# A change to a kernel

A Trainium2 kernel in raw Bass. Each change is traced through the code before it is run; then its result is given, and at the end why.

## The inputs

From the reference program:

~~~python
kernel_name = 'mk_vit_tower_cls_d2_tok_img768_r4_ee7c51'
~~~

The reference program's inputs, by name, type and shape:

~~~text
x: float32 [32, 3, 96, 96]
cls_tok: float32 [1, 1, 192]
L0_tok_ln_weight: float32 [3840]
L0_tok_ln_bias: float32 [3840]
L0_tok_proj_weight: float32 [192, 3840]
L0_tok_proj_bias: float32 [192]
L0_attn_W_qkv: float32 [192, 576]
L0_attn_b_qkv: float32 [576]
L0_ffn_ln1_g: float32 [192]
L0_ffn_ln1_b: float32 [192]
L0_ffn_qkv_w: float32 [192, 576]
L0_ffn_qkv_b: float32 [576]
L0_ffn_proj_w: float32 [192, 192]
L0_ffn_proj_b: float32 [192]
L0_ffn_ln2_g: float32 [192]
L0_ffn_ln2_b: float32 [192]
L0_ffn_gate_w: float32 [192, 8]
L0_ffn_w1: float32 [8, 192, 768]
L0_ffn_b1: float32 [8, 768]
L0_ffn_w2: float32 [8, 768, 192]
L0_ffn_b2: float32 [8, 192]
L1_attn_norm_scale: float32 [192]
L1_attn_norm_bias: float32 [192]
L1_attn_W_attn: float32 [192, 576]
L1_attn_b_attn: float32 [576]
L1_attn_W_proj: float32 [192, 192]
L1_attn_b_proj: float32 [192]
L1_attn_sinks: float32 [12]
L1_attn_rezero: float32 [1]
L1_ffn_Ws: float32 [192, 8]
L1_ffn_bs: float32 [8]
L1_ffn_W1: float32 [8, 192, 768]
L1_ffn_b1: float32 [8, 768]
L1_ffn_W2: float32 [8, 768, 192]
L1_ffn_b2: float32 [8, 192]
~~~

## The kernel

This version passes the check below. Parts that the changes do not touch are left out, as marked.

~~~python
from contextlib import ExitStack
import numpy as np
import concourse.bass as bass
from concourse import mybir
F32 = mybir.dt.float32
BF16 = mybir.dt.bfloat16
I32 = mybir.dt.int32
ALU = mybir.AluOpType
ACT = mybir.ActivationFunctionType
AX = mybir.AxisListType
B, C, IMG, PATCH = 32, 3, 96, 16
D = 192
N = (IMG // PATCH) ** 2 + 1
T = B * N
R = 3 * N
TILES = -(-T // R)
TAIL = T - (TILES - 1) * R
PAIRS = (TILES - 1) // 2
KD = 96
# ... lines 20 to 25 stand in the diff
HALO = PATCH + 2
SPOTS = [(i, j) for i in range(HALO) for j in range(HALO)
         if not (i in (0, HALO - 1) and j in (0, HALO - 1))]
# ... lines 29 to 34 left out
CHUNKS = [range(a, min(a + CHUNK, TILES)) for a in range(0, TILES, CHUNK)]
BLK = 128
PICKS = (2, 1)
# ... lines 38 to 44 stand in the diff
    def __init__(self, whole):
        self.whole, self.at = whole, 0
    def take(self, shape):
        n = int(np.prod(shape[1:]))
        flat = self.whole[0:shape[0], self.at:self.at + n]
        self.at += n
        assert self.at <= self.whole.shape[1]
        names = "abc"[:len(shape) - 1]
        return flat.rearrange(f"p ({' '.join(names)}) -> p {' '.join(names)}", **dict(zip(names, shape[1:])))
def build(nc, a, out):
    with ExitStack() as ctx:
        def sb(name, shape, dt=F32):
            return ctx.enter_context(nc.sbuf_tensor(name, shape, dt))
        def pb(name, shape, dt=F32):
            return ctx.enter_context(nc.psum_tensor(name, shape, dt))
# ... lines 60 to 69 stand in the diff
        count = w2_room.take([R, KT])
        rootcount = w2_room.take([R, KT])
        w1 = sb("w1", [128, 2, EXPERTS, FF])
# ... lines 73 to 83 left out
        bv_a = sb("bv_a", [R, D])
        ropecos = sb("ropecos", [R, HD])
        ropesin = sb("ropesin", [R, HD])
        W = []
        for l in range(2):
# ... lines 89 to 101 stand in the diff
        xall = sb("xall", [R, TILES, D])
# ... lines 103 to 115 stand in the diff
        gatesT = sb("gatesT", [EXPERTS, T])
        valid = sb("valid", [R, TILES])
        below = sb("below", [R, R])
# ... lines 119 to 121 left out
        keep = sb("keep", [R, TILES, EXPERTS])
        nfill = sb("nfill", [R, EXPERTS, FILLS])
        nblocks = sb("nblocks", [R, EXPERTS])
        before = sb("before", [R, EXPERTS, EXPERTS])
# ... lines 126 to 130 left out
        pos = sb("pos", [R, TILES, EXPERTS])
        picked = sb("picked", [R, TILES, EXPERTS])
        slotf = sb("slotf", [R, 2, TILES])
        slot = sb("slot", [R, 2, TILES], I32)
        weight = sb("weight", [R, 2, TILES])
# ... lines 136 to 144 stand in the diff
        zin = [w2_room.take([R, KT]) for _ in range(2)]
        yT = [w2_room.take([TP, TC, R]) for _ in range(2)]
        small = slots("small", [R, 16])
        stats = slots("stats", [R, 6])
# ... lines 149 to 187 stand in the diff
                  "y_evac h_done", f"_m{l}") for l in range(2)]
        w_in = [sem(f"w_in_{l}") for l in range(2)]
        xb_in = [sem(f"xb_in_{l}") for l in range(2)]
        y_stored = [sem(f"y_stored_{l}") for l in range(2)]
        back_in = [sem(f"back_in_{t}") for t in range(TILES)]
        zero_set, zero_filled = sem("zero_set"), sem("zero_filled")
        dve_step = sem("dve_step")
        pool_step = sem("pool_step")
        out_done = sem("out_done")
# ... lines 197 to 202 left out
        def hrow(t, n):
            return tile_of(h, t, n)
# ... lines 205 to 208 left out
        class Steps:
# ... lines 210 to 216 left out
            def did(self, ins):
                ins.then_inc(self.s, 1)
                self.n += 1
                return self.n
            def after(self, n):
                v = self.base + n
                self.eng.wait_ge(self.s, v if self.i is None else self.i * self.per + v)
        def two(buf, bank, parts, n):
            return buf[0:parts, bank, 0:2 * R].rearrange("p (c n) -> p c n", c=2)[:, :, 0:n]
        def bias_bank(k):
            return [ps[0][:, 0], ps[0][:, 1], ps[1][:, 0], ps[1][:, 1], pm[0][:, 0], pm[0][:, 1]][k]
        def gatesT_bank(k):
# ... lines 229 to 237 stand in the diff
        tok_loads += [(rootcount[:], a["c_rootcount"].partition_broadcast(R)), (ident[:], a["c_ident"]),
# ... lines 239 to 256 stand in the diff
                       (blockno[:], a["c_blockno"])]
        TOK_IN, REST_IN = 16 * len(tok_loads), 16 * len(rest_loads)
        @block.sync
        def _(sp):
            for dst, src in tok_loads:
                sp.dma_start(dst, src).then_inc(tok_in, 16)
            for dst, src in rest_loads:
                sp.dma_start(dst, src).then_inc(rest_in, 16)
# ... lines 265 to 271 stand in the diff
                                 ).then_inc(w_in[l], 16)
                sp.dma_start(w1[KD:KD + 1, 0], a[f"b1_{l}"]).then_inc(w_in[l], 16)
            def load_w2(l):
# ... lines 275 to 277 left out
            def load_block(l, b):
                at = slice(b * BLK, (b + 1) * BLK) if isinstance(b, int) else bass.ds(b * BLK, BLK)
                if not isinstance(b, int) or b:
                    sp.wait_ge(M[l]["x_turned"], b)
                sp.dma_start(xb[:], xs[l][at, :]).then_inc(xb_in[l], 16)
            def store_block(l, b):
                at = slice(b * BLK, (b + 1) * BLK) if isinstance(b, int) else bass.ds(b * BLK, BLK)
                sp.wait_ge(M[l]["y_evac"], Y_CREDIT + b + 1)
                sp.dma_start(ys[l][at, :], yb[:]).then_inc(y_stored[l], 16)
# ... lines 287 to 297 left out
            sp.wait_ge(tokrow_mm, 1)
# ... lines 299 to 310 left out
            sp.dma_start(out[full:T, :], h[0:TAIL, TILES - 1, :]).then_inc(out_done, 16)
            sp.wait_ge(out_done, 32)
        @block.scalar
        def _(act):
            def copy(dst, src):
                return nc.scalar.activation(dst, src, ACT.Copy)
            def affine(dst, src, gain, shift, n):
                for c in range(2):
                    last = nc.scalar.activation(dst[:, c, 0:n], src[:, c, 0:n], ACT.Identity,
                                                bias=shift[:, c:c + 1], scale=gain[:, c:c + 1])
# ... lines 321 to 330 left out
            def decay_attention(tiles):
                for p, t, n, _ in tiles:
                    act.wait_ge(A["turned"], t + 1)
                    copy(xnT[p][:, :, 0:n], two(pm[p], 0, KD, n)).then_inc(A["xnT_done"], 1)
            def heads_attention(l, tiles):
                s, w = L, W[l]
                for p, t, n, k in tiles:
                    act.wait_ge(s["turned"], k + 1)
# ... lines 339 to 361 stand in the diff
                        last = affine(xnT[p], two(pm[p], 1, KD, n), gain2, shift2, n)
                    else:
                        last = copy(xnT[p][:, :, 0:n], two(pm[p], 1, KD, n))
                    last.then_inc(s["xnT2_done"], 1)
            def experts(l):
                m = M[l]
                act.wait_ge(m["gates_shifted"], 1)
                nc.scalar.activation(gates[:], gates[:], ACT.Exp).then_inc(m["gates_exp"], 1)
                with act.Fori(0, BLOCKS[l]) as b:
                    for half in range(2):
                        act.wait_ge(m["up_mm"], b * 2 + (half + 1))
# ... lines 373 to 384 left out
            act.dma_start(xin[0][0:TAIL], a["x"][(TILES - 1) * R:T, :]).then_inc(x_in[0], 16)
# ... lines 386 to 392 left out
                heads_attention(1, pair(i, 1))
            heads_attention(1, tail(1))
            experts(1)
# ... lines 396 to 410 stand in the diff
                for p, t, n, k in tiles:
                    pool.wait_ge(ready, k + 1)
                    nc.gpsimd.tensor_tensor(small[p][0:n, dst:dst + m], small[p][0:n, src:src + m],
                                            minushalf[0:n, 0:m], ALU.pow).then_inc(done, 1)
            def tokens(tiles):
# ... lines 416 to 418 left out
                                            ).then_inc(A["weighted"], 1)
                root(tiles, A["tok_var"], A["tok_root"], 8, 9)
                root(tiles, A["var_ready"], A["root_done"], 2, 4)
# ... lines 422 to 433 stand in the diff
                            last = nc.gpsimd.tensor_tensor(
                                rot2[p][0:n, :, c::2], qk[p][0:n, :, 1 - c::2],
                                ropesin[0:n, c::2].unsqueeze(1).to_broadcast((n, 2 * H, HD // 2)), ALU.mult)
                            last.then_inc(s["swapped"], 1)
                root(tiles, s["var_ready2"], s["root_done2"], 2, 4)
                if l == 0:
                    for p, t, n, k in tiles:
                        pool.wait_ge(s["y_done"], k + 1)
                        nc.gpsimd.tensor_tensor(hrow(t, n), hrow(t, n), x1[p][0:n], ALU.add
                                                ).then_inc(s["h_added"], 1)
                for p, t, n, k in tiles:
                    pool.wait_ge(s["normed2"], k + 1)
                    nc.gpsimd.tensor_copy(tile_of(xall, t, n), xn[p][0:n]).then_inc(s["kept"], 1)
            def experts(l):
                m = M[l]
                pool.wait_ge(m["slots_done"], 1)
                pool.wait_ge(zero_filled, 32)
                pool.wait_ge(L["kept"], (l + 1) * TILES)
                for t in range(TILES):
                    for j in range(PICKS[l]):
                        at = bass.IndirectOffsetOnAxis(ap=slot[0:rows(t), j, t:t + 1], axis=0)
                        nc.gpsimd.indirect_dma_start(out=xs[l], out_offset=at, in_=xall[0:rows(t), t, :],
                                                     in_offset=None).then_inc(m["scattered"], 16)
                pool.wait_ge(y_stored[l], 16 * (Y_CREDIT + BLOCKS[l]))
                for t in range(TILES):
                    for j in range(PICKS[l]):
                        at = bass.IndirectOffsetOnAxis(ap=slot[0:rows(t), j, t:t + 1], axis=0)
                        nc.gpsimd.indirect_dma_start(out=back[0:rows(t), j, t, :], out_offset=None, in_=ys[l],
                                                     in_offset=at).then_inc(back_in[t], 16)
# ... lines 463 to 473 left out
        def _(dve):
# ... lines 475 to 479 left out
            def row_stats(tiles, src, ready, stats_done, done):
                at = {}
# ... lines 482 to 503 left out
            def tokens(tiles, loads):
                at = {}
# ... lines 506 to 526 left out
            def decay_attention(tiles):
                normalise(tiles, from_h, xn, A["h0_done"], A["stats_done"], A["var_ready"], A["root_done"], A["normed"])
                for p, t, n, _ in tiles:
# ... lines 530 to 534 left out
                    V.tensor_tensor(v_a[p][0:n], pm[p][0:n, 1, 0:D], bv_a[0:n], ALU.add).then_inc(A["qkv_done"], 1)
                for p, t, n, _ in tiles:
                    dve.wait_ge(A["score_mm"], t + 1)
                    V.tensor_tensor(sT_a[p][0:n, 0:n], pm[p][0:n, 0, 0:n], decay[0:n, 0:n], ALU.mult
                                    ).then_inc(A["score_done"], 1)
                for p, t, n, _ in tiles:
                    dve.wait_ge(A["out_mm"], t + 1)
                    V.tensor_tensor(hrow(t, n), hrow(t, n), pm[p][0:n, 1, 0:D], ALU.add).then_inc(A["h1_done"], 1)
            def heads_attention(l, tiles):
                s, w = L, W[l]
                at = {}
                if l == 0:
                    at = row_stats(tiles, from_h, A["h1_done"], s["stats_done"], None)
                    for p, t, n, k in tiles:
                        st.after(at[p])
                        V.scalar_tensor_tensor(small[p][0:n, 3:4], small[p][0:n, 2:3], EPS, small[p][0:n, 1:2],
                                               ALU.mult, ALU.add).then_inc(s["var_ready"], 1)
                    for p, t, n, k in tiles:
                        dve.wait_ge(s["root_done"], k + 1)
                        V.tensor_scalar(xn[p][0:n], hrow(t, n), small[p][0:n, 0:1], small[p][0:n, 5:6],
                                        ALU.subtract, ALU.mult).then_inc(s["normed"], 1)
                        V.tensor_scalar(x1[p][0:n], hrow(t, n), small[p][0:n, 0:1], small[p][0:n, 4:5],
                                        ALU.subtract, ALU.mult).then_inc(s["x1_done"], 1)
                else:
                    normalise(tiles, from_h, xn, M[0]["h_done"], s["stats_done"], s["var_ready"], s["root_done"], s["normed"])
                for p, t, n, k in tiles:
                    dve.wait_ge(s["qkv_mm"], k + 1)
                    acc = pm[p][0:n, 0, 0:2 * D].rearrange("p (h d) -> p h d", d=HD)
# ... lines 563 to 568 stand in the diff
                if l == 1:
                    for p, t, n, k in tiles:
                        dve.wait_ge(s["qk_added"], t + 1)
# ... lines 572 to 574 left out
                    for p, t, n, k in tiles:
                        st.after(at[p])
                        dve.wait_ge(s["swapped"], t * 2 + 2)
                        V.tensor_tensor(qkpad[p][0:n, :, :, 0:HD].rearrange("p a h d -> p (a h) d"),
# ... lines 579 to 629 stand in the diff
                for p, t, n, k in tiles:
                    dve.wait_ge(s["logit_mm"], k + 1)
                    V.tensor_tensor(tile_of(logits, t, n), pm[p][0:n, 0, 0:EXPERTS], bs[0:n, l], ALU.add
                                    ).then_inc(s["logit_done"], 1)
                _, _, _, k = tiles[-1]
# ... lines 635 to 637 left out
            def choose(l):
                m = M[l]
                shape = (R, TILES, EXPERTS, EXPERTS)
                mine = logits[:].unsqueeze(3).to_broadcast(shape)
                other = logits[:].unsqueeze(2).to_broadcast(shape)
                dve.wait_ge(L["logit_done"], (l + 1) * TILES)
# ... lines 644 to 656 left out
                V.scalar_tensor_tensor(keep[:], rank[:], PICKS[l] - 0.5, valid[:].unsqueeze(2).to_broadcast(
                    (R, TILES, EXPERTS)), ALU.is_lt, ALU.mult).then_inc(m["keep_done"], 1)
# ... lines 659 to 716 left out
            def experts(l):
# ... lines 718 to 760 left out
                for t in range(TILES):
                    dve.wait_ge(back_in[t], backs[l])
                    n = rows(t)
                    for j in range(PICKS[l]):
                        ins = V.scalar_tensor_tensor(h[0:n, t, :], back[0:n, j, t, :], weight[0:n, j, t:t + 1],
# ... lines 766 to 771 left out
            V.memset(xbT[KD:KD + 1, 0], 1.0).then_inc(pads_set, 1)
            dve.wait_ge(tok_in, TOK_IN)
            at = {}
            for s in range(5):
                for c in range(TC):
# ... lines 777 to 780 left out
                    ins = V.scalar_tensor_tensor(etok[:, c], wsh[:, s, c], gsh[:, s, c:c + 1], etok[:, c],
# ... lines 782 to 786 left out
            dve.wait_ge(tokrow_mm, 1)
            V.tensor_tensor(tokrow[:], pm[0][0:1, 0, 0:D], tokbias[:], ALU.add).then_inc(tokrow_done, 1)
            dve.wait_ge(base_mm, 1)
            n = st.did(V.tensor_copy(base[:], pm[0][0:R, 1, 0:D]))
# ... lines 791 to 799 stand in the diff
                decay_attention(pair(i))
                heads_attention(0, pair(i))
                st.leave(PAIRS)
            tokens(tail(), PAIRS + 1)
# ... lines 804 to 813 stand in the diff
        def _(pe):
            def mm(dst, lhsT, rhs, first=True, last=True):
                return nc.tensor.matmul(dst, lhsT, rhs, start=first, stop=last, skip_group_check=True)
# ... lines 817 to 831 left out
            def turn_rows(tiles, bank, ready, done, src):
                for p, t, n, k in tiles:
                    pe.wait_ge(ready, k + 1)
                    for c in range(2):
                        last = turn(pm[p][0:KD, bank, c * R:c * R + n], src(p, n, c), n)
                    last.then_inc(done, 1)
            def half_rows(p, n, c):
                return xn[p][0:n, c * KD:(c + 1) * KD]
            def decay_attention(tiles):
                turn_rows(tiles, 0, A["normed"], A["turned"], half_rows)
                for p, t, n, _ in tiles:
                    pe.wait_ge(A["xnT_done"], t + 1)
# ... lines 844 to 849 left out
                    last.then_inc(A["qkv_mm"], 1)
                for p, t, n, _ in tiles:
                    pe.wait_ge(A["qkv_done"], t * 2 + 2)
                    for c in range(2):
                        last = mm(pm[p][0:n, 0, 0:n], qkT_a[p][:, 2 + c, 0:n], qkT_a[p][:, c, 0:n], c == 0, c == 1)
                    last.then_inc(A["score_mm"], 1)
# ... lines 856 to 869 stand in the diff
                for p, t, n, k in tiles:
                    pe.wait_ge(s["xnT_done"], k + 1)
# ... lines 872 to 875 left out
                    last.then_inc(s["qkv_mm"], 1)
                def turn_heads(p, n, which, bank):
                    src = qkpad[p][0:n, which].rearrange("p (c r) d -> p c (r d)", c=HC)
                    for c in range(HC):
                        last = turn(pm[p][:, bank, c * R:c * R + n], src[:, c], n)
                    return last
                for p, t, n, k in tiles:
                    pe.wait_ge(s["qk_done"], k + 1)
# ... lines 884 to 921 stand in the diff
                    pe.wait_ge(s["xnT2_done"], k + 1)
                    for c in range(2):
                        last = mm(pm[p][0:n, 0, 0:EXPERTS], xnT[p][:, c, 0:n], w["gate"][:, c], c == 0, c == 1)
                    last.then_inc(s["logit_mm"], 1)
            def experts(l):
# ... lines 927 to 929 left out
                for t in range(TILES - 1):
                    later = TILES - 1 - t
# ... lines 932 to 943 left out
                for t in range(TILES):
                    mm(bias_bank(t // 2)[0:rows(t), t % 2 * D:(t % 2 + 1) * D], gatesT[:, t * R:t * R + rows(t)],
                       W[l]["b2"][:]).then_inc(m["bias_mm"], 1)
                pe.wait_ge(m["bias_added"], TILES)
                pe.wait_ge(w_in[l], 16 * (3 + FB))
# ... lines 949 to 956 left out
                def up(b):
                    e = expert_of(b)
                    pe.wait_ge(m["xbT_done"], b * 2 + 2)
                    for half in range(2):
                        cols = slice(half * HALF, (half + 1) * HALF)
# ... lines 962 to 996 left out
            last.then_inc(tokrow_mm, 1)
            pe.wait_ge(tokrow_done, 1)
            mm(pm[0][0:R, 1, 0:D], roles[:, 0, :], tokrow[:], True, False)
            mm(pm[0][0:R, 1, 0:D], roles[:, 1, :], clsrow[:], False, True).then_inc(base_mm, 1)
# ... lines 1001 to 1007 stand in the diff
                heads_attention(0, pair(i))
            tokens(tail())
# ... lines 1010 to 1016 left out
def constants():
    i = np.arange(R)
    image, pos = i // N, i % N
    same = image[:, None] == image[None, :]
# ... lines 1021 to 1028 stand in the diff
    sin = np.repeat(np.sin(ang), 2, axis=1).astype(np.float32)
    sin[:, 0::2] *= -1
    cnt = np.zeros((C, len(SPOTS)), np.float32)
# ... lines 1032 to 1034 left out
    cnt = cnt.reshape(-1)
    roles = np.stack([pos != 0, pos == 0])[None].astype(np.float32)
    n = np.arange(EXPERTS)
# ... lines 1038 to 1044 stand in the diff
        "c_fills": (BLK * np.arange(FILLS)).astype(np.float32),
        "c_blockno": np.arange(max(BLOCKS)).astype(np.float32)[None],
        "c_earlier": (n[None, :] < n[:, None]).astype(np.float32),
# ... lines 1048 to 1057 left out
def laid_out(x):
# ... lines 1059 to 1067 left out
    def by_spot(v):
        padded = np.concatenate([v, np.zeros_like(v[:1])])
        got = padded[src]
# ... lines 1071 to 1076 stand in the diff
        "bsh": by_spot(f["L0_tok_ln_bias"]), "tok_bias": f["L0_tok_proj_bias"].reshape(1, D),
        "L0_attn_W_qkv": f["L0_attn_W_qkv"],
# ... lines 1079 to 1091 stand in the diff
        a[f"b1_{l}"] = b1.reshape(1, EXPERTS, FF)
    return a
def kernel(**inputs):
# ... lines 1095 to 1104 left out
~~~

## The check

Each version is built for the chip and then run in the instruction-level simulator with its race detector on. The run must end, and the outputs must be finite and agree with the reference within bounds. A version can fail by a data race, a semaphore race, a deadlock, NaN or inf, wrong values, a read of memory that it has not written, or a refusal by the build. The simulator fills memory that was never written with NaN and refuses most reads of bytes that still belong to an earlier tile.

## Change 1, to the kernel above

~~~diff
--- before.py
+++ after.py
@@ -20,6 +20,9 @@
 H, HD = 12, 16
 HP = 32
 HC = H * HP // 128
+QUADS = 128 // HP
+SINK_ROW = HD + 4
+K1 = R + 1
 EXPERTS, FF = 8, 768
 FB = FF // 128
 SHIFTS = ((0, 0), (0, -1), (0, 1), (-1, 0), (1, 0))
@@ -38,7 +41,7 @@
 BLOCKS = [(k * T - EXPERTS) // BLK + EXPERTS for k in PICKS]
 FILLS = -(-T // BLK)
 HALF = FF // 2
-PER_PASS = (12, 14)
+PER_PASS = (12, 8)
 def rows(t):
     return TAIL if t == TILES - 1 else R
 class Room:
@@ -60,10 +63,10 @@
         def sem(name):
             return ctx.enter_context(nc.semaphore(name))
         ident = sb("ident", [128, 128])
-        identb = sb("identb", [R, R], BF16)
-        blockmask = sb("blockmask", [R, 3, R], BF16)
-        causal_q = sb("causal_q", [R, 3, R], BF16)
-        causal_k = sb("causal_k", [R, 3, R], BF16)
+        identb = sb("identb", [K1, K1], BF16)
+        causal_q = sb("causal_q", [K1, QUADS, K1], BF16)
+        causal_k = sb("causal_k", [K1, QUADS, R], BF16)
+        spread = sb("spread", [128, 128])
         decay = sb("decay", [R, R])
         w2 = sb("w2", [128, FB, EXPERTS, D])
         w2_room = Room(w2[:].rearrange("p b e n -> p (b e n)"))
@@ -89,13 +92,13 @@
             W.append(dict(
                 qkv=sb(f"qkv{l}", [KD, 2, 3 * D]), bqkv=sb(f"bqkv{l}", [R, 3 * D]),
                 gain=sb(f"gain{l}", [KD, 2]), shift=sb(f"shift{l}", [KD, 2]),
-                proj=sb(f"proj{l}", [KD, 2, D]), bproj=sb(f"bproj{l}", [R, D]),
+                proj=sb(f"proj{l}", [128, HC, D]),
                 gate=sb(f"gate{l}", [KD, 2, EXPERTS]),
                 b2=sb(f"b2_{l}", [EXPERTS, D]),
             ))
         gain2 = sb("gain2", [KD, 2])
         shift2 = sb("shift2", [KD, 2])
-        sinks = sb("sinks", [R, H])
+        sinks = sb("sinks", [128, HC])
         rezero = sb("rezero", [R, 1])
         bs = sb("bs", [R, 2, EXPERTS])
         h = sb("h", [R, TILES, D])
@@ -103,13 +106,13 @@
         logits = sb("logits", [R, TILES, EXPERTS])
         gates = sb("gates", [R, TILES, EXPERTS])
         earlier = sb("earlier", [R, EXPERTS, EXPERTS])
-        e_store = sb("e_store", [128, 2 * 4 * HC * R])
+        e_store = sb("e_store", [128, 2 * H * R])
         e_room, other = Room(e_store[:]), Room(e_store[:])
-        e = [e_room.take([R, 4, HC, R]) for _ in range(2)]
+        e = [e_room.take([K1, HC, QUADS, R]) for _ in range(2)]
+        masks = Room(e_store[:]).take([K1, 2, K1])
         hb = other.take([BLK, FF])
         cmp = other.take([R, TILES, EXPERTS, EXPERTS])
         cmq = other.take([R, TILES, EXPERTS, EXPERTS])
-        masks = cmp.rearrange("r t e f -> r (t e f)")[:, 0:3 * R].rearrange("r (k n) -> r k n", k=3)
         rank = sb("rank", [R, TILES, EXPERTS])
         top = sb("top", [R, TILES])
         gsum = sb("gsum", [R, TILES])
@@ -136,9 +139,11 @@
         back = Room(w2_room.whole).take([R, 2, TILES, D])
         xb = sb("xb", [BLK, D])
         xbT = sb("xbT", [KD + 1, 2, BLK])
-        hbT = sb("hbT", [128, FB, BLK])
-        yb = sb("yb", [BLK, D])
-        zeros = sb("zeros", [BLK, D])
+        scratch = [sb(f"scratch_{p}", [128, 3 * 2 * D]) for p in range(2)]
+        rooms0, rooms1 = [Room(x[:]) for x in scratch], [Room(x[:]) for x in scratch]
+        room = Room(scratch[0][:])
+        hbT = room.take([128, FB, BLK])
+        yb = room.take([BLK, D])
         def slots(name, shape, dt=F32):
             return [sb(f"{name}_{p}", shape, dt) for p in range(2)]
         xin = [w2_room.take([R, KT]) for _ in range(2)]
@@ -149,39 +154,36 @@
         minushalf = sb("minushalf", [R, 2])
         xn = slots("xn", [R, D])
         xnT = slots("xnT", [KD, 2, R])
-        qkT_a = slots("qkT_a", [KD, 4, R])
-        v_a = slots("v_a", [R, D])
-        sT_a = slots("sT_a", [R, R])
+        qkT_a = [x.take([KD, 4, R]) for x in rooms0]
+        v_a = [x.take([R, D]) for x in rooms0]
+        sT_a = [x.take([R, R]) for x in rooms0]
         x1 = slots("x1", [R, D])
-        x1b = slots("x1b", [R, D])
-        qk = slots("qk", [R, 2 * H, HD])
-        rot = slots("rot", [R, 2 * H, HD])
-        rot2 = slots("rot2", [R, 2 * H, HD])
+        qk = [x.take([R, 2 * H, HD]) for x in rooms1]
+        rot = [x.take([R, 2 * H, HD]) for x in rooms1]
+        rot2 = [x.take([R, 2 * H, HD]) for x in rooms1]
         qkpad = slots("qkpad", [R, 2, H, HP])
-        vone = slots("vone", [R, H, HD + 1])
-        kT = slots("kT", [128, HC, R])
+        vone = slots("vone", [K1, H, HP])
+        kT = slots("kT", [128, HC, K1])
         qT = slots("qT", [128, HC, R])
-        qTm = slots("qTm", [128, HC, R])
-        negmax = slots("negmax", [R, H])
-        den = slots("den", [R, H])
-        o = slots("o", [R, H, HD])
-        oT = slots("oT", [KD, 2, R])
+        kTd = slots("kTd", [128, HC, QUADS, K1])
+        qTd = slots("qTd", [128, HC, QUADS, R])
+        oTs = qT
+        oT = kT
         ps = [pb(f"ps{i}", [128, 2, 512]) for i in range(2)]
         pm = [pb(f"pm{i}", [128, 2, 512]) for i in range(2)]
         tok_in = sem("tok_in")
         rest_in = sem("rest_in")
         etok_done = sem("etok_done")
-        tokrow_mm, tokrow_done, base_mm, base_done = (sem(x) for x in
-                                                      ("tokrow_mm", "tokrow_done", "base_mm", "base_done"))
+        tokrow_mm, tokrow_done, base_mm = (sem(x) for x in ("tokrow_mm", "tokrow_done", "base_mm"))
         pads_set, masks_cast = sem("pads_set"), sem("masks_cast")
         x_in = [sem(f"x_in{p}") for p in range(2)]
         def sems(names, tag=""):
             return {n: sem(n + tag) for n in names.split()}
         A = sems("centred weighted squared tok_var tok_root stats_done var_ready root_done tok_turned tok_evac_act tok_evac_dve tok_mm h0_done normed turned "
                  "xnT_done qkv_mm qkv_done score_mm score_done out_mm h1_done", "_a")
-        L = sems("stats_done stats_done2 var_ready root_done var_ready2 root_done2 normed turned xnT_done qkv_mm qk_added swapped qk_done v_done qk_turned kT_done qT_done "
-                  "score_mm max_done negmax_done sink_exp q_turned qTm_done scoreT_mm exp_done pv_mm o_done "
-                  "o_turned oT_done proj_mm x1_done x1b_done y_done normed2 turned2 xnT2_done logit_mm logit_done "
+        L = sems("stats_done stats_done2 var_ready root_done var_ready2 root_done2 normed turned xnT_done qkv_mm qk_added swapped qk_done v_done qk_turned kTd_act kTd_dve qT_done kT_done "
+                  "score_mm max_done q_turned qTd_act qTd_dve scoreT_mm exp_done pv_mm oTs_done "
+                  "sums_mm oT_done proj_mm x1_done y_done normed2 turned2 xnT2_done logit_mm logit_done "
                   "kept h_added", "_l")
         M = [sems("gates_shifted gates_exp gates_done gatesT_mm gatesT_done bias_mm bias_added keep_done slots_mm "
                   "experts_found slots_done scattered x_turned xbT_done up_mm gelu_done h_turned hbT_done down_mm "
@@ -229,9 +231,11 @@
             return [pm[1][:, 0], pm[1][:, 1], ps[1][:, 0]][k]
         def three(buf, bank, n, parts=128):
             return buf[0:parts, bank, 0:HC * R].rearrange("p (c n) -> p c n", c=HC)[:, :, 0:n]
-        def scores(half, n):
-            return ps[half][0:n, :, 0:HC * R].rearrange("p r (c n) -> p r c n", c=HC)[:, :, :, 0:n]
-        PADS = 7
+        def score_bank(use, parts, m):
+            return ps[use % 4 // 2][0:parts, use % 2, 0:QUADS * m].rearrange("p (r m) -> p r m", r=QUADS)
+        def own_quadrants(bufd, r, n):
+            return bufd[HP * r:HP * (r + 1), :, r, 0:n]
+        PADS = 6
         Y_CREDIT = 1
         tok_loads = [(count[:], a["c_count"].partition_broadcast(R)), (gsh[:], a["gsh"]), (bsh[:], a["bsh"])]
         tok_loads += [(wsh[:, s], a["wsh"][:, s]) for s in range(5)]
@@ -239,18 +243,20 @@
                       (roles[:], a["c_roles"]), (clsrow[:], a["cls_tok"]), (tokbias[:], a["tok_bias"])]
         rest_loads = [
             (w_a[:], a["L0_attn_W_qkv"].rearrange("(c p) n -> p c n", p=KD)), (bqk_a[:], a["attn_bqk"]),
-            (bv_a[:], a["attn_bv"].partition_broadcast(R)), (decay[:], a["c_decay"]), (masks[:], a["c_masks"])]
+            (bv_a[:], a["attn_bv"].partition_broadcast(R)), (decay[:], a["c_decay"]), (masks[:], a["c_masks"]),
+            (spread[:], a["c_spread"])]
+        for p in range(2):
+            rest_loads += [(qkpad[p][:], a["c_pads"]), (vone[p][:], a["c_vone"])]
         for l in range(2):
             w = W[l]
             rest_loads += [
                 (w["qkv"][:], a[f"qkv{l}"].rearrange("(c p) n -> p c n", p=KD)),
                 (w["bqkv"][:], a[f"bqkv{l}"].partition_broadcast(R)), (w["gain"][:], a[f"gain{l}"]),
-                (w["shift"][:], a[f"shift{l}"]), (w["proj"][:], a[f"proj{l}"].rearrange("(c p) n -> p c n", p=KD)),
-                (w["bproj"][:], a[f"bproj{l}"].partition_broadcast(R)),
+                (w["shift"][:], a[f"shift{l}"]), (w["proj"][:], a[f"proj{l}"]),
                 (w["gate"][:], a[f"gate{l}"].rearrange("(c p) n -> p c n", p=KD)),
                 (w["b2"][:], a[f"b2_{l}"])]
         rest_loads += [(gain2[:], a["gain2"]), (shift2[:], a["shift2"]), (ropecos[:], a["c_cos"]),
-                       (ropesin[:], a["c_sin"]), (sinks[:], a["sinks"].partition_broadcast(R)),
+                       (ropesin[:], a["c_sin"]), (sinks[:], a["sinks"]),
                        (rezero[:], a["rezero"].partition_broadcast(R)), (bs[:], a["bs"].partition_broadcast(R)),
                        (earlier[:], a["c_earlier"].partition_broadcast(R)), (valid[:], a["c_valid"]),
                        (below[:], a["c_below"]), (fills[:], a["c_fills"].partition_broadcast(R)),
@@ -265,7 +271,7 @@
             sp.wait_ge(zero_set, 1)
             for l in range(2):
                 sp.dma_start(xs[l].rearrange("(b p) d -> p b d", p=BLK),
-                             zeros[:].unsqueeze(1).to_broadcast((BLK, BLOCKS[l], D))).then_inc(zero_filled, 16)
+                             xb[:].unsqueeze(1).to_broadcast((BLK, BLOCKS[l], D))).then_inc(zero_filled, 16)
             def load_w1(l):
                 for c in range(2):
                     sp.dma_start(w1[0:KD, c], a[f"w1_{l}"][:, c * KD:(c + 1) * KD, :].rearrange("e p n -> p e n")
@@ -339,23 +345,25 @@
                     affine(xnT[p], two(pm[p], 0, KD, n), w["gain"], w["shift"], n).then_inc(s["xnT_done"], 1)
                 for p, t, n, k in tiles:
                     act.wait_ge(s["qk_turned"], k + 1)
+                    for r in range(QUADS - 1):
+                        last = copy(own_quadrants(kTd[p], r, n), three(pm[p], 0, n)[HP * r:HP * (r + 1)])
+                    last.then_inc(s["kTd_act"], 1)
+                for p, t, n, k in tiles:
+                    act.wait_ge(s["kTd_dve"], k + 1)
                     copy(kT[p][:, :, 0:n], three(pm[p], 0, n)).then_inc(s["kT_done"], 1)
-                if l == 1:
-                    for p, t, n, k in tiles:
-                        act.wait_ge(s["negmax_done"], t + 1)
-                        nc.scalar.activation(den[p][0:n], den[p][0:n], ACT.Exp, scale=HD ** -0.5
-                                             ).then_inc(s["sink_exp"], 1)
                 for p, t, n, k in tiles:
                     act.wait_ge(s["q_turned"], k + 1)
-                    copy(qTm[p][:, :, 0:n], three(pm[p], 1, n)).then_inc(s["qTm_done"], 1)
-                for p, t, n, k in tiles:
-                    for half in range(2):
-                        act.wait_ge(s["scoreT_mm"], k * 2 + (half + 1))
-                        nc.scalar.activation(e[p][0:n, 2 * half:2 * half + 2, :, 0:n], scores(half, n), ACT.Exp,
+                    for r in range(QUADS - 1):
+                        last = copy(own_quadrants(qTd[p], r, n), three(pm[p], 1, n)[HP * r:HP * (r + 1)])
+                    last.then_inc(s["qTd_act"], 1)
+                for p, t, n, k in tiles:
+                    for c in range(HC):
+                        act.wait_ge(s["scoreT_mm"], k * HC + (c + 1))
+                        nc.scalar.activation(e[p][0:n + l, c, :, 0:n], score_bank(6 + 3 * p + c, n + l, n), ACT.Exp,
                                              scale=HD ** -0.5).then_inc(s["exp_done"], 1)
                 for p, t, n, k in tiles:
-                    act.wait_ge(s["o_turned"], k + 1)
-                    copy(oT[p][:, :, 0:n], two(pm[p], 1, KD, n)).then_inc(s["oT_done"], 1)
+                    act.wait_ge(s["pv_mm"], k + 1)
+                    copy(oTs[p][:, :, 0:n], three(pm[p], 0, n)).then_inc(s["oTs_done"], 1)
                 for p, t, n, k in tiles:
                     act.wait_ge(s["turned2"], k + 1)
                     if l == 0:
@@ -396,15 +404,13 @@
         @block.gpsimd
         def _(pool):
             for p in range(2):
-                nc.gpsimd.memset(qkpad[p][:], 0.0).then_inc(pool_step, 1)
-                nc.gpsimd.memset(vone[p][:], 1.0).then_inc(pads_set, 1)
+                nc.gpsimd.memset(kTd[p][:], 0.0).then_inc(pads_set, 1)
+                nc.gpsimd.memset(qTd[p][:], 0.0).then_inc(pads_set, 1)
             nc.gpsimd.memset(logits[:], 0.0).then_inc(pads_set, 1)
             nc.gpsimd.memset(minushalf[:], -0.5).then_inc(pool_step, 1)
-            nc.gpsimd.memset(zeros[:], 0.0).then_inc(zero_set, 1)
+            nc.gpsimd.memset(xb[:], 0.0).then_inc(zero_set, 1)
             nc.gpsimd.memset(ones[:], 1.0).then_inc(pads_set, 1)
-            pool.wait_ge(pool_step, 3)
-            for p in range(2):
-                nc.gpsimd.memset(qkpad[p][:, 1, :, HD:HD + 1], 1.0).then_inc(pads_set, 1)
+            pool.wait_ge(pool_step, 1)
             pool.wait_ge(tok_in, TOK_IN)
             pool.wait_ge(rest_in, REST_IN)
             def root(tiles, ready, done, src, dst, m=1):
@@ -422,12 +428,7 @@
             def heads_attention(l, tiles):
                 s = L
                 root(tiles, s["var_ready"], s["root_done"], 2, 4, 2 - l)
-                if l == 0:
-                    for p, t, n, k in tiles:
-                        pool.wait_ge(s["x1_done"], k + 1)
-                        nc.gpsimd.tensor_tensor(x1b[p][0:n], x1[p][0:n], W[0]["bproj"][0:n], ALU.add
-                                                ).then_inc(s["x1b_done"], 1)
-                else:
+                if l == 1:
                     for p, t, n, k in tiles:
                         pool.wait_ge(s["qk_added"], t + 1)
                         for c in range(2):
@@ -563,6 +564,7 @@
                     bias = w["bqkv"][0:n, 0:2 * D].rearrange("p (h d) -> p h d", d=HD)
                     dst = qkpad[p][0:n, :, :, 0:HD].rearrange("p a h d -> p (a h) d") if l == 0 else qk[p][0:n]
                     V.tensor_tensor(dst, acc, bias, ALU.add).then_inc(s["qk_done" if l == 0 else "qk_added"], 1)
+                    V.memset(qkpad[p][0:n, 0, :, HD], 0.0)
                     V.tensor_tensor(vone[p][0:n, :, 0:HD], pm[p][0:n, 1, 0:D].rearrange("p (h d) -> p h d", d=HD),
                                     w["bqkv"][0:n, 2 * D:3 * D].rearrange("p (h d) -> p h d", d=HD), ALU.add
                                     ).then_inc(s["v_done"], 1)
@@ -579,51 +581,34 @@
                                         rot[p][0:n], rot2[p][0:n], ALU.add).then_inc(s["qk_done"], 1)
                 for p, t, n, k in tiles:
                     dve.wait_ge(s["qk_turned"], k + 1)
+                    r = QUADS - 1
+                    V.tensor_copy(own_quadrants(kTd[p], r, n), three(pm[p], 0, n)[HP * r:HP * (r + 1)]
+                                  ).then_inc(s["kTd_dve"], 1)
                     V.tensor_copy(qT[p][:, :, 0:n], three(pm[p], 1, n)).then_inc(s["qT_done"], 1)
                 for p, t, n, k in tiles:
-                    for half in range(2):
-                        dve.wait_ge(s["score_mm"], k * 2 + (half + 1))
-                        to = qkpad[p][0:n, 0, :, HD] if l == 0 else negmax[p][0:n]
-                        V.tensor_reduce(to.rearrange("p (c r) -> p r c", r=4)[:, 2 * half:2 * half + 2, :],
-                                        scores(half, n), AX.X, ALU.max, negate=True).then_inc(s["max_done"], 1)
-                if l == 1:
-                    for p, t, n, k in tiles:
-                        dve.wait_ge(s["max_done"], k * 2 + 2)
-                        at[p] = st.did(V.scalar_tensor_tensor(qkpad[p][0:n, 0, :, HD], sinks[0:n], -HD ** 0.5,
-                                                              negmax[p][0:n], ALU.mult, ALU.min))
-                    for p, t, n, k in tiles:
-                        st.after(at[p])
-                        V.scalar_tensor_tensor(den[p][0:n], sinks[0:n], HD ** 0.5, qkpad[p][0:n, 0, :, HD],
-                                               ALU.mult, ALU.add).then_inc(s["negmax_done"], 1)
-                for p, t, n, k in tiles:
-                    dve.wait_ge(s["pv_mm"], k + 1)
-                    acc = pm[p][0:n, 0, 0:H * (HD + 1)].rearrange("p (h d) -> p h d", d=HD + 1)
-                    if l == 0:
-                        at[p] = st.did(V.reciprocal(den[p][0:n], acc[:, :, HD]))
-                    else:
-                        dve.wait_ge(s["sink_exp"], t + 1)
-                        at[p] = st.did(V.tensor_tensor(den[p][0:n], acc[:, :, HD], den[p][0:n], ALU.add))
-                if l == 1:
-                    for p, t, n, k in tiles:
-                        st.after(at[p])
-                        at[p] = st.did(V.reciprocal(den[p][0:n], den[p][0:n]))
+                    for c in range(HC):
+                        dve.wait_ge(s["score_mm"], k * HC + (c + 1))
+                        V.tensor_reduce(qkpad[p][0:n, 0, QUADS * c:QUADS * (c + 1), HD],
+                                        score_bank(3 * p + c, n, n + l), AX.X, ALU.max, negate=True
+                                        ).then_inc(s["max_done"], 1)
+                for p, t, n, k in tiles:
+                    dve.wait_ge(s["q_turned"], k + 1)
+                    r = QUADS - 1
+                    V.tensor_copy(own_quadrants(qTd[p], r, n), three(pm[p], 1, n)[HP * r:HP * (r + 1)]
+                                  ).then_inc(s["qTd_dve"], 1)
+                for p, t, n, k in tiles:
+                    dve.wait_ge(s["sums_mm"], k + 1)
+                    at[p] = st.did(V.reciprocal(oT[p][:, :, 0:n], three(pm[p], 1, n)))
                 for p, t, n, k in tiles:
                     st.after(at[p])
-                    acc = pm[p][0:n, 0, 0:H * (HD + 1)].rearrange("p (h d) -> p h d", d=HD + 1)
-                    V.tensor_tensor(o[p][0:n], acc[:, :, 0:HD], den[p][0:n].unsqueeze(2).to_broadcast((n, H, HD)),
-                                    ALU.mult).then_inc(s["o_done"], 1)
+                    V.tensor_tensor(oT[p][:, :, 0:n], oTs[p][:, :, 0:n], oT[p][:, :, 0:n], ALU.mult
+                                    ).then_inc(s["oT_done"], 1)
                 for p, t, n, k in tiles:
                     dve.wait_ge(s["proj_mm"], k + 1)
                     if l == 0:
-                        dve.wait_ge(s["x1b_done"], k + 1)
-                        V.tensor_tensor(x1[p][0:n], pm[p][0:n, 0, 0:D], x1b[p][0:n], ALU.add
-                                        ).then_inc(s["y_done"], 1)
+                        V.tensor_tensor(x1[p][0:n], pm[p][0:n, 0, 0:D], x1[p][0:n], ALU.add).then_inc(s["y_done"], 1)
                     else:
-                        at[p] = st.did(V.tensor_tensor(x1[p][0:n], pm[p][0:n, 0, 0:D], w["bproj"][0:n], ALU.add))
-                if l == 1:
-                    for p, t, n, k in tiles:
-                        st.after(at[p])
-                        V.scalar_tensor_tensor(hrow(t, n), x1[p][0:n], rezero[0:n, 0:1], hrow(t, n),
+                        V.scalar_tensor_tensor(hrow(t, n), pm[p][0:n, 0, 0:D], rezero[0:n, 0:1], hrow(t, n),
                                                ALU.mult, ALU.add).then_inc(s["y_done"], 1)
                 src = (lambda p, t, n: x1[p][0:n]) if l == 0 else from_h
                 normalise(tiles, src, xn, s["y_done"], s["stats_done2"], s["var_ready2"], s["root_done2"], s["normed2"])
@@ -791,9 +776,15 @@
             st.after(n)
             dve.wait_ge(pads_set, PADS)
             dve.wait_ge(rest_in, REST_IN)
-            V.tensor_copy(identb[:], ident[0:R, 0:R]).then_inc(masks_cast, 1)
-            for k, m in enumerate((blockmask, causal_q, causal_k)):
-                V.tensor_copy(m[:], masks[:, k].unsqueeze(1).to_broadcast((R, 3, R))).then_inc(masks_cast, 1)
+            V.tensor_copy(identb[:], ident[0:K1, 0:K1]).then_inc(masks_cast, 1)
+            for k, (m, cols) in enumerate(((causal_q, K1), (causal_k, R))):
+                V.tensor_copy(m[:], masks[:, k, 0:cols].unsqueeze(1).to_broadcast((K1, QUADS, cols))
+                              ).then_inc(masks_cast, 1)
+            sinks_scaled = st.did(V.tensor_scalar(sinks[:], sinks[:], HD ** 0.5, None, ALU.mult))
+            def sink_key(p, n):
+                st.did(V.tensor_copy(kT[p][:, :, n], sinks[:]))
+                for r in range(QUADS):
+                    st.did(V.tensor_copy(kTd[p][HP * r:HP * (r + 1), :, r, n], sinks[HP * r:HP * (r + 1)]))
             with dve.Fori(0, PAIRS) as i:
                 st.enter(i, PER_PASS[0])
                 tokens(pair(i), i + 1)
@@ -804,10 +795,16 @@
             decay_attention(tail())
             heads_attention(0, tail())
             experts(0)
+            for p in range(2):
+                sink_key(p, R)
+            st.after(st.n)
             with dve.Fori(0, PAIRS) as i:
                 st.enter(i, PER_PASS[1])
                 heads_attention(1, pair(i, 1))
                 st.leave(PAIRS)
+            sink_key(0, TAIL)
+            st.did(V.memset(vone[0][64:K1, :, 0:HD], 0.0))
+            st.after(st.n)
             heads_attention(1, tail(1))
             experts(1)
         @block.tensor
@@ -856,14 +853,10 @@
                 for p, t, n, _ in tiles:
                     pe.wait_ge(A["score_done"], t + 1)
                     mm(pm[p][0:n, 1, 0:D], sT_a[p][0:n, 0:n], v_a[p][0:n]).then_inc(A["out_mm"], 1)
-            def head_scores(half, n, mask, left, right, k):
-                for r in (2 * half, 2 * half + 1):
-                    mm(scores(half, n)[:, r % 2], identb[0:n, 0:n], mask[0:n, :, 0:n], True, False)
-                for c in range(HC):
-                    for r in (2 * half, 2 * half + 1):
-                        last = mm(scores(half, n)[:, r % 2, c], left[HP * r:HP * r + k, c, 0:n],
-                                  right[HP * r:HP * r + k, c, 0:n], False, True)
-                return last
+            def chunk_scores(dst, mask, left, right):
+                if mask is not None:
+                    mm(dst, identb[0:mask.shape[0], 0:dst.shape[0]], mask, True, False)
+                return mm(dst, left, right, mask is None, True)
             def heads_attention(l, tiles):
                 s, w = L, W[l]
                 turn_rows(tiles, 0, s["normed"], s["turned"], half_rows)
@@ -884,38 +877,42 @@
                     pe.wait_ge(s["v_done"], k + 1)
                     turn_heads(p, n, 1, 0)
                     turn_heads(p, n, 0, 1).then_inc(s["qk_turned"], 1)
-                for j, (p, t, n, k) in enumerate(tiles):
+                for p, t, n, k in tiles:
+                    pe.wait_ge(s["kTd_act"], k + 1)
+                    pe.wait_ge(s["qT_done"], k + 1)
+                    m = n + l
+                    for c in range(HC):
+                        if p == 1 and c:
+                            pe.wait_ge(s["max_done"], k * HC - (HC - c))
+                        chunk_scores(score_bank(3 * p + c, n, m), causal_q[0:n, :, 0:m] if l else None,
+                                     qT[p][:, c, 0:n], kTd[p][:, c, :, 0:m]).then_inc(s["score_mm"], 1)
+                for p, t, n, k in tiles:
+                    pe.wait_ge(s["max_done"], k * HC + HC)
+                    turn_heads(p, n, 0, 1).then_inc(s["q_turned"], 1)
+                for p, t, n, k in tiles:
                     pe.wait_ge(s["kT_done"], k + 1)
-                    pe.wait_ge(s["qT_done"], k + 1)
-                    for half in range(2):
-                        if j == 1:
-                            pe.wait_ge(s["max_done"], k * 2 + (half - 1))
-                        head_scores(half, n, blockmask if l == 0 else causal_q, qT[p], kT[p], HD
-                                    ).then_inc(s["score_mm"], 1)
-                for p, t, n, k in tiles:
-                    pe.wait_ge(s["max_done"] if l == 0 else s["negmax_done"], k * 2 + 2 if l == 0 else t + 1)
-                    turn_heads(p, n, 0, 1).then_inc(s["q_turned"], 1)
-                for j, (p, t, n, k) in enumerate(tiles):
-                    pe.wait_ge(s["qTm_done"], k + 1)
-                    for half in range(2):
-                        if j == 0:
-                            pe.wait_ge(s["max_done"], (k + (len(tiles) - 1)) * 2 + (half + 1))
-                        else:
-                            pe.wait_ge(s["exp_done"], k * 2 + (half - 1))
-                        head_scores(half, n, blockmask if l == 0 else causal_k, kT[p], qTm[p], HD + 1
-                                    ).then_inc(s["scoreT_mm"], 1)
-                for p, t, n, k in tiles:
-                    pe.wait_ge(s["exp_done"], k * 2 + 2)
-                    acc = pm[p][0:n, 0, 0:H * (HD + 1)].rearrange("p (h d) -> p h d", d=HD + 1)
-                    for hd in range(H):
-                        last = mm(acc[:, hd], e[p][0:n, hd % 4, hd // 4, 0:n], vone[p][0:n, hd])
+                    pe.wait_ge(s["qTd_act"], k + 1)
+                    pe.wait_ge(s["qTd_dve"], k + 1)
+                    m = n + l
+                    for c in range(HC):
+                        if p == 1 and c:
+                            pe.wait_ge(s["exp_done"], k * HC - (HC - c))
+                        chunk_scores(score_bank(6 + 3 * p + c, m, n), causal_k[0:m, :, 0:n] if l else None,
+                                     kT[p][:, c, 0:m], qTd[p][:, c, :, 0:n]).then_inc(s["scoreT_mm"], 1)
+                for p, t, n, k in tiles:
+                    for c in range(HC):
+                        pe.wait_ge(s["exp_done"], k * HC + (c + 1))
+                        for r in range(QUADS):
+                            last = mm(pm[p][HP * r:HP * (r + 1), 0, c * R:c * R + n],
+                                      vone[p][0:n + l, QUADS * c + r], e[p][0:n + l, c, r, 0:n])
                     last.then_inc(s["pv_mm"], 1)
-                turn_rows(tiles, 1, s["o_done"], s["o_turned"],
-                          lambda p, n, c: o[p][0:n].rearrange("p h d -> p (h d)")[:, c * KD:(c + 1) * KD])
+                for p, t, n, k in tiles:
+                    pe.wait_ge(s["oTs_done"], k + 1)
+                    mm(three(pm[p], 1, n), spread[:], oTs[p][:, :, 0:n]).then_inc(s["sums_mm"], 1)
                 for p, t, n, k in tiles:
                     pe.wait_ge(s["oT_done"], k + 1)
-                    for c in range(2):
-                        last = mm(pm[p][0:n, 0, 0:D], oT[p][:, c, 0:n], w["proj"][:, c], c == 0, c == 1)
+                    for c in range(HC):
+                        last = mm(pm[p][0:n, 0, 0:D], oT[p][:, c, 0:n], w["proj"][:, c], c == 0, c == HC - 1)
                     last.then_inc(s["proj_mm"], 1)
                 turn_rows(tiles, 1, s["normed2"], s["turned2"], half_rows)
                 for p, t, n, k in tiles:
@@ -1001,7 +998,7 @@
             pe.wait_ge(etok_done, TC)
             pe.wait_ge(pads_set, PADS)
             pe.wait_ge(rest_in, REST_IN)
-            pe.wait_ge(masks_cast, 4)
+            pe.wait_ge(masks_cast, 3)
             with pe.Fori(0, PAIRS) as i:
                 tokens(pair(i))
                 decay_attention(pair(i))
@@ -1021,8 +1018,19 @@
     later = pos[:, None] >= pos[None, :]
     decay = np.where(same.T & later.T, np.float32(0.99) ** (pos[None, :] - pos[:, None]).clip(0).astype(np.float32),
                      np.float32(0)) / np.sqrt(np.float32(D))
-    def mask(keep):
-        return np.where(keep, 0.0, -1e30).astype(np.float32)
+    causal = np.zeros((2, K1, K1), np.float32)
+    causal[0, :R, :R] = np.where(same & (pos[None, :] > pos[:, None]), -1e30, 0)
+    causal[1] = causal[0].T
+    pads = np.zeros((R, 2, H, HP), np.float32)
+    pads[:, 1, :, HD] = 1
+    for k in range(3):
+        pads[:, 0, :, HD + 1 + k] = (image == k)[:, None]
+        pads[:, 1, :, HD + 1 + k] = np.where(image == k, 0, -1e30)[:, None]
+    pads[:, 0, :, SINK_ROW] = 1
+    vone = np.zeros((K1, H, HP), np.float32)
+    vone[:, :, HD] = 1
+    row = np.arange(128)
+    spread = (row[:, None] % HP == HD) & (row[:, None] // HP == row[None, :] // HP)
     freqs = np.float32(1.0) / np.float32(10000.0) ** (np.arange(0, HD, 2, dtype=np.float32) / np.float32(HD))
     ang = pos[:, None].astype(np.float32) * freqs[None, :].astype(np.float32)
     cos = np.repeat(np.cos(ang), 2, axis=1).astype(np.float32)
@@ -1038,7 +1046,8 @@
     valid = (np.arange(TILES) * R)[None, :] + i[:, None] < T
     return {
         "c_ident": np.eye(128, dtype=np.float32),
-        "c_masks": np.stack([mask(same), mask(same & later), mask(same & later.T)], axis=1),
+        "c_masks": np.ascontiguousarray(causal.swapaxes(0, 1)),
+        "c_pads": pads, "c_vone": vone, "c_spread": spread.astype(np.float32),
         "c_decay": decay.astype(np.float32), "c_count": cnt, "c_rootcount": np.sqrt(cnt / PD).astype(np.float32),
         "c_roles": roles, "c_cos": cos, "c_sin": sin,
         "c_valid": valid.astype(np.float32), "c_below": (i[:, None] < i[None, :]).astype(np.float32),
@@ -1071,6 +1080,14 @@
         return np.ascontiguousarray(got.reshape((5, TC, TP) + v.shape[1:]).swapaxes(1, 2).swapaxes(0, 1))
     def halves(v):
         return np.ascontiguousarray(v.reshape(2, KD).T)
+    def by_heads(v, bias):
+        padded = np.zeros((HC, QUADS, HP, D), v.dtype)
+        padded[:, :, :HD] = v.reshape(HC, QUADS, HD, D)
+        padded[0, 0, HD] = bias
+        return np.ascontiguousarray(padded.reshape(HC, 128, D).swapaxes(0, 1))
+    sinks = np.zeros((QUADS, HP, HC), np.float32)
+    sinks[:, HD] = HD ** -0.5
+    sinks[:, SINK_ROW] = f["L1_attn_sinks"].reshape(HC, QUADS).T
     a = {
         "x": np.ascontiguousarray(tokens), "cls_tok": f["cls_tok"].reshape(1, D),
         "wsh": by_spot(f["L0_tok_proj_weight"].T), "gsh": by_spot(f["L0_tok_ln_weight"]),
@@ -1079,13 +1096,13 @@
         "attn_bqk": np.ascontiguousarray(f["L0_attn_b_qkv"][:2 * D].reshape(4, KD).T),
         "attn_bv": np.ascontiguousarray(f["L0_attn_b_qkv"][2 * D:]),
         "qkv0": f["L0_ffn_qkv_w"], "bqkv0": f["L0_ffn_qkv_b"], "gain0": halves(f["L0_ffn_ln1_g"]),
-        "shift0": halves(f["L0_ffn_ln1_b"]), "proj0": f["L0_ffn_proj_w"], "bproj0": f["L0_ffn_proj_b"],
+        "shift0": halves(f["L0_ffn_ln1_b"]), "proj0": by_heads(f["L0_ffn_proj_w"], f["L0_ffn_proj_b"]),
         "gate0": f["L0_ffn_gate_w"], "w1_0": f["L0_ffn_w1"], "w2_0": f["L0_ffn_w2"], "b2_0": f["L0_ffn_b2"],
         "gain2": halves(f["L0_ffn_ln2_g"]), "shift2": halves(f["L0_ffn_ln2_b"]),
         "qkv1": f["L1_attn_W_attn"], "bqkv1": f["L1_attn_b_attn"], "gain1": halves(f["L1_attn_norm_scale"]),
-        "shift1": halves(f["L1_attn_norm_bias"]), "proj1": f["L1_attn_W_proj"], "bproj1": f["L1_attn_b_proj"],
+        "shift1": halves(f["L1_attn_norm_bias"]), "proj1": by_heads(f["L1_attn_W_proj"], f["L1_attn_b_proj"]),
         "gate1": f["L1_ffn_Ws"], "w1_1": f["L1_ffn_W1"], "w2_1": f["L1_ffn_W2"], "b2_1": f["L1_ffn_b2"],
-        "sinks": f["L1_attn_sinks"], "rezero": f["L1_attn_rezero"],
+        "sinks": sinks.reshape(128, HC), "rezero": f["L1_attn_rezero"],
         "bs": np.stack([np.zeros(EXPERTS, np.float32), f["L1_ffn_bs"]]),
     }
     for l, b1 in enumerate((f["L0_ffn_b1"], f["L1_ffn_b1"])):
~~~

### Trace

1. Hunks in order.
   - Constants QUADS=4, SINK_ROW=20, K1=112 (R=111, TILES=11, TAIL=74, PAIRS=5); PER_PASS[1] 14→8.
   - identb and the causal masks grow to K1, blockmask goes, spread arrives. proj is [128,HC,D], bproj goes, sinks is [128,HC].
   - e, masks, hb and cmp share e_store. zeros goes. scratch[2] holds qkT_a/v_a/sT_a, qk/rot/rot2 and hbT/yb. kTd and qTd are new; oTs=qT, oT=kT.
   - Semaphores renamed: kTd_act/dve, qTd_act/dve, oTs_done, sums_mm. PADS 7→6.
   - Loads add c_pads, c_vone, c_spread. xb is the zero source.
   - ACT, DVE and PE attention are rewritten by chunk c (3) instead of by half. masks_cast 4→3. Host constants change.

2. Room sums. `e` takes 2×3·4·111 = 2664 of `2 * H * R` = 2664. masks takes 224; hb+cmp+cmq = 768+704+704 = 2176. scratch is 1152 wide: rooms0 444+192+111 = 747, rooms1 3·384 = 1152, room 768+192 = 960. All fit the assert in `take`. Per-partition SBUF grows by a few KiB (kTd and qTd add about 21 KB, most of it repaid by the removed slots); the full total cannot be formed because declarations are left out.

3. Score banks. `use % 4 // 2` and `use % 2`: p=0 uses 0,1,2 and p=1 uses 3,0,1; the transposed scores use 2,3,0 and 1,2,3. The widest is 4·112 = 448 columns, within one bank of 512. Is bank 0 reused before its max is read? For p=1, c=1 the wait is max_done ≥ 3k−2, the first reduce of the previous tile; c=2 gives 3k−1. For k=1 these are 1 and 2, correct. Before the transposed scores, PE waits `k * HC + HC` for both tiles, so all six reads are over. For uses 10 and 11 the waits are exp_done ≥ 3k−2 and 3k−1, which free banks 2 and 3. Closed.

4. pm banks. Bank 0 holds turned k, then PV, then the projection. ACT reads quadrants 0–2 while DVE reads quadrant 3 in the same bank; the Trainium skill's PSUM page says different quadrants of one bank may be accessed together. ACT's full kT copy waits `kTd_dve`. PE writes PV only after `kT_done`, and the projection after `oTs_done` (through oT_done). Bank 1: turned q is read by DVE into qT; PE rewrites it after max_done, which follows qT on DVE. The sums matmul comes after qTd_act and qTd_dve. Closed.

5. PV operands: output `pm[p][HP * r:HP * (r + 1), 0, ...]` has M=32 from lhsT [n+l,32], at column tiles 0/32/64/96, which the Trainium skill's TensorE page allows. Each matmul starts its own region and never accumulates, so clearing bits of the bank × quadrant loses nothing.

6. Arithmetic. Rows 17–19 carry image indicators against 0/−1e30, row 16 carries negmax against 1, row 20 carries 1 against the sink. The sink column has row 16 = HD^-0.5·HD^0.5 = 1 and row 20 = 4·sink, giving negmax+4·sink. The memset of column HD makes the first pass use 0. The sums matmul spreads row 16 over its quadrant, so oT row 16 of chunk 0 is 1 and meets the bias in `padded[0, 0, HD]`. Tail: key 74 gets the sink, vone rows 64–111 are zeroed and V then rewrites rows 0–73. causal column 74 against rows 0–73 is 0, since index 74 is image 2. Closed.

7. Aliases. oT writes columns 0:n of kT, so sink column n survives. rot2[0] overlaps yb: layer 1 starts only after h_done, which needs back_in, which Pool issues after `y_stored`. masks overlaps e[0]: ACT's first exp follows PE's wait on masks_cast. xb: its first load reads xs after the scatter, and Pool scatters after `zero_filled` 32; the printed lines do not show the load's own wait, and it is not guessed at.

8. DVE step counts. Pass 0 swaps one reciprocal per tile for another: 12 stays. Pass 1 drops the sink minimum, the den add and the x1 add, 2 each, so 14−6 = 8. The in-place product waits `st.after(at[p])`. Good.

9. pads_set. The old increments: vone 2, logits 1, ones 1, qkpad column 2, and on DVE `V.memset(xbT[KD:KD + 1, 0], 1.0).then_inc(pads_set, 1)`: 7, exactly the old `PADS = 7`. The new increments: in the loop kTd and qTd give 4, logits 1, `nc.gpsimd.memset(ones[:], 1.0).then_inc(pads_set, 1)` 1, so Pool makes 6. The xbT line on DVE is untouched and makes a seventh. `PADS = 6`.

10. Is one of the seven perhaps gone? The diff does not touch the xbT line, and xb's memset goes to zero_set, minushalf to pool_step. So the sum is 7 against a wait for 6.

11. Consequence: `pe.wait_ge(pads_set, PADS)` can be met by Pool's six with DVE's memset outstanding, or by DVE's one plus five from Pool with `ones` outstanding. `dve.wait_ge(pads_set, PADS)` likewise: DVE has issued its own memset first, so it can pass with Pool's last memset unfinished. Two engines that nothing orders against each other feed one threshold. Does another wait repair this? `rest_in` and `masks_cast` say nothing of Pool's last memset, and a later full wait on pads_set is not in the printed lines.

12. Would data suffer first? kTd and qTd are Pool's first memsets, so five of six from Pool cover them; `ones` and xbT are used only in the experts phase, much later. The values are likely right in any actual run, so the defect shows as the ambiguous wait rather than as wrong numbers or NaN.

13. pool_step: old 3, now only minushalf, and `pool.wait_ge(pool_step, 1)` agrees. masks_cast: identb plus two masks is 3, agreeing with PE's wait.

14. Weighing: banks, aliases, step counts and arithmetic hold. The pads_set threshold is one short of its seven increments from Pool and DVE, met at the start of every run before any attention. The forecast is a semaphore race on pads_set; behind it stand an unseen space total and a possible data race on `ones`.

Verdict before the run: it fails with a semaphore race (chance of passing: 8 in 100).

### Result

The version passed the check.

## Why change 1 passed

A near version failed with a data race:

~~~text
PsumBankConflict: PSUM bank conflict (core 0): Activation READ(pm0) and the earlier DVE READ(pm0) both use PSUM bank 4, partitions 96-127, and nothing orders them: the earlier instruction is DVE instruction #94 and engine Activation is only synchronized with DVE instructions through #93.
Prior Instruction I-1108 : DVE TensorCopy wait:S[qk_turned_l]>=R[DVE_tmp_997] out=[dt.float32@kTd_0_set+129360:[[1344, 32], [448, 3], [1, 111]]] in=[dt.float32@pm0_set+98304:[[1024, 32], [1, 333]]] 
[cut]
~~~

From that version to this one:

~~~diff
--- before.py
+++ after.py
@@ -182,5 +182,5 @@
         A = sems("centred weighted squared tok_var tok_root stats_done var_ready root_done tok_turned tok_evac_act tok_evac_dve tok_mm h0_done normed turned "
                  "xnT_done qkv_mm qkv_done score_mm score_done out_mm h1_done", "_a")
-        L = sems("stats_done stats_done2 var_ready root_done var_ready2 root_done2 normed turned xnT_done qkv_mm qk_added swapped qk_done v_done qk_turned kTd_act kTd_dve kT_done "
+        L = sems("stats_done stats_done2 var_ready root_done var_ready2 root_done2 normed turned xnT_done qkv_mm qk_added swapped qk_done v_done qk_turned kTd_act kTd_dve qT_done kT_done "
                   "score_mm max_done q_turned qTd_act qTd_dve scoreT_mm exp_done pv_mm oTs_done "
                   "sums_mm oT_done proj_mm x1_done y_done normed2 turned2 xnT2_done logit_mm logit_done "
@@ -350,4 +350,5 @@
                     last.then_inc(s["kTd_act"], 1)
                 for p, t, n, k in tiles:
+                    act.wait_ge(s["kTd_dve"], k + 1)
                     copy(kT[p][:, :, 0:n], three(pm[p], 0, n)).then_inc(s["kT_done"], 1)
                 for p, t, n, k in tiles:
@@ -582,6 +583,7 @@
                     dve.wait_ge(s["qk_turned"], k + 1)
                     r = QUADS - 1
-                    V.tensor_copy(own_quadrants(kTd[p], r, n), three(pm[p], 0, n)[HP * r:HP * (r + 1)])
-                    V.tensor_copy(qT[p][:, :, 0:n], three(pm[p], 1, n)).then_inc(s["kTd_dve"], 1)
+                    V.tensor_copy(own_quadrants(kTd[p], r, n), three(pm[p], 0, n)[HP * r:HP * (r + 1)]
+                                  ).then_inc(s["kTd_dve"], 1)
+                    V.tensor_copy(qT[p][:, :, 0:n], three(pm[p], 1, n)).then_inc(s["qT_done"], 1)
                 for p, t, n, k in tiles:
                     for c in range(HC):
@@ -878,5 +880,5 @@
                 for p, t, n, k in tiles:
                     pe.wait_ge(s["kTd_act"], k + 1)
-                    pe.wait_ge(s["kTd_dve"], k + 1)
+                    pe.wait_ge(s["qT_done"], k + 1)
                     m = n + l
                     for c in range(HC):
~~~

The riskiest place is PSUM bank 4, the first bank of `pm[0]`. DVE reads quadrant 3 of the turned keys into `kTd` while ACT later reads all 128 partitions with `copy(kT[p][:, :, 0:n], three(pm[p], 0, n))`. The rule comes from the message and the Trainium skill's PSUM page: two engines may not use one bank and quadrant unordered, even when both only read.

In the near version `kTd_dve` was raised by the later qT copy and only PE waited on it, so ACT's full copy could overlap DVE's read. The message names the DVE side, the TensorCopy into `kTd_0_set` (DVE #94), with ACT synchronized only through #93, at partitions 96-127. Its ACT side is shown only as a read of `pm0`, and the full kT copy is the ACT read of that bank and quadrant which no wait orders.

Here the increment sits on the kTd copy itself and ACT runs `act.wait_ge(s["kTd_dve"], k + 1)` first. The qT copy has its own `qT_done`. PE waits on that, and because DVE completes in order it also covers the kTd copy. ACT's earlier copies take quadrants 0 to 2 only, so they need no order against DVE.

The `pads_set` threshold is also sound on the printed order: DVE's memset is complete before either wait, so 6 means DVE's one plus Pool's first five.

On a chip. No chip run of this version is shown, and a pass in the simulator leaves that open.

The trace in hindsight. Step 11 went wrong. The count is right: seven printed increments against `PADS = 6`. It was then assumed that nothing orders DVE's memset before the waits. But `V.memset(xbT[KD:KD + 1, 0], 1.0)` precedes the `tokrow_done` increment on DVE, and PE runs `pe.wait_ge(tokrow_done, 1)` before its wait on `pads_set`. DVE itself runs `st.after(n)` on its later base copy. So "Pool's six with DVE's memset outstanding" cannot occur.

With Pool in FIFO order (the Trainium skill's PSUM page), only `ones` can be outstanding, and one fixed set of increments meets the wait: kTd, qTd, logits and DVE's memset. The trace saw in step 12 that these suffice, yet step 14 still forecast a semaphore race from the short count, and the verdict gave a pass only 8 in 100.

The second fault named, a race on `ones`, is not reported in the passing version. Its memset precedes all of Pool's later increments, such as `root_done`, which DVE awaits before the experts; this likely orders its use. Step 4 closed the PSUM hazard correctly.

To carry over. When a threshold is below the number of increments from two engines, check which increments earlier waits have already forced and which one can be missing, before calling the wait ambiguous. When an evacuation is split by quadrant between engines, check each full-height read against the other engine's quadrant.
